# Moving the retention gather matmul of batches 2 and 3 to split float32r operands, with the constant staged, the head scale moved after it, and the schedule shifted one slot

A Trainium2 kernel in raw Bass, reviewed for correctness before it was run.

## The reference

~~~python
import numpy as np
import jax
import jax.numpy as jnp
def _softmax(x, axis=-1):
    return jax.nn.softmax(x, axis=axis)
def _gelu(x):
    return jax.nn.gelu(x, approximate=True)
def _silu(x):
    return jax.nn.silu(x)
def _sigmoid(x):
    return jax.nn.sigmoid(x)
def _layernorm(x, axis=-1, eps=1e-05):
    m = jnp.mean(x, axis=axis, keepdims=True)
    v = jnp.var(x, axis=axis, keepdims=True)
    return (x - m) / jnp.sqrt(v + eps)
def _scatter_add(tgt, idx, src, axis=0):
    return tgt.at[idx].add(src)
def _segment_sum(src, seg, n):
    return jax.ops.segment_sum(src, seg, n)
kernel_name = 'mk_adaln_d1_jaxref_r8_784c1a'
def setup_inputs(seed: int=0):
    np.random.seed(seed)
    _w = jnp.asarray
    def _L0_attn_setup():
        import jax, jax.numpy as jnp
        import numpy as np
        EMBED_DIM = 128
        NUM_HEADS = 16
        HEAD_DIM = EMBED_DIM // NUM_HEADS
        SCALING = HEAD_DIM ** (-0.5)
        EPS = 1e-05
        def _rope(seq_len):
            inv_freq = 1.0 / 10000.0 ** (jnp.arange(0, HEAD_DIM, 2, dtype=jnp.float32) / HEAD_DIM)
            freqs = jnp.arange(seq_len, dtype=jnp.float32)[:, None] * inv_freq[None, :]
            emb = jnp.concatenate([freqs, freqs], axis=-1)
            return (jnp.cos(emb), jnp.sin(emb))
        def _rotate(x, cos, sin):
            d = x.shape[-1]
            x1, x2 = (x[..., :d // 2], x[..., d // 2:])
            rotated = jnp.concatenate([-x2, x1], axis=-1)
            return x * cos + rotated * sin
        key = jax.random.key(seed)
        ks = jax.random.split(key, 6)
        B, S, D = (2, 256, EMBED_DIM)
        scale = D ** (-0.5)
        return {'x': jax.random.normal(ks[0], (B, S, D), jnp.float32), 'Wq': jax.random.normal(ks[1], (D, D), jnp.float32) * scale, 'Wk': jax.random.normal(ks[2], (D, D), jnp.float32) * scale, 'Wv': jax.random.normal(ks[3], (D, D), jnp.float32) * scale, 'Wg': jax.random.normal(ks[4], (D, D), jnp.float32) * scale, 'Wo': jax.random.normal(ks[5], (D, D), jnp.float32) * scale, 'gn_w': jnp.ones((D,), jnp.float32), 'gn_b': jnp.zeros((D,), jnp.float32)}
    _L0_attn_in = _L0_attn_setup()
    def _L0_ffn_setup():
        import jax, jax.numpy as jnp
        import numpy as np
        DIM = 128
        HID = 256
        OUT = 128
        NE = 8
        TOPK = 2
        def _xavier(key, shape):
            fan_in, fan_out = (shape[-2], shape[-1])
            lim = jnp.sqrt(6.0 / (fan_in + fan_out))
            return jax.random.uniform(key, shape, jnp.float32, -lim, lim)
        key = jax.random.key(seed)
        ks = jax.random.split(key, 8)
        X = jax.random.normal(ks[0], (4, 128, DIM), jnp.float32)
        W1 = _xavier(ks[1], (NE, DIM, HID))
        W3 = _xavier(ks[2], (NE, DIM, HID))
        W2 = _xavier(ks[3], (NE, HID, OUT))
        b1 = jnp.zeros((NE, HID), jnp.float32)
        b3 = jnp.zeros((NE, HID), jnp.float32)
        b2 = jnp.zeros((NE, OUT), jnp.float32)
        Wg = _xavier(ks[4], (DIM, NE))
        bg = jnp.zeros((NE,), jnp.float32)
        Wf = _xavier(ks[5], (OUT, OUT))
        bf = jnp.zeros((OUT,), jnp.float32)
        return {'X': X, 'W1': W1, 'b1': b1, 'W3': W3, 'b3': b3, 'W2': W2, 'b2': b2, 'Wg': Wg, 'bg': bg, 'Wf': Wf, 'bf': bf}
    _L0_ffn_in = _L0_ffn_setup()
    _L0_c = _w((lambda *s: np.random.randn(*s).astype(np.float32) * 0.05)(4, 128))
    _L0_wmod = _w((lambda *s: np.random.randn(*s).astype(np.float32) * 0.05)(128, 6 * 128) * 128 ** (-0.5))
    _d = {'L0_attn_x': _L0_attn_in['x'], 'L0_attn_Wq': _L0_attn_in['Wq'], 'L0_attn_Wk': _L0_attn_in['Wk'], 'L0_attn_Wv': _L0_attn_in['Wv'], 'L0_attn_Wg': _L0_attn_in['Wg'], 'L0_attn_Wo': _L0_attn_in['Wo'], 'L0_attn_gn_w': _L0_attn_in['gn_w'], 'L0_attn_gn_b': _L0_attn_in['gn_b'], 'L0_ffn_W1': _L0_ffn_in['W1'], 'L0_ffn_b1': _L0_ffn_in['b1'], 'L0_ffn_W3': _L0_ffn_in['W3'], 'L0_ffn_b3': _L0_ffn_in['b3'], 'L0_ffn_W2': _L0_ffn_in['W2'], 'L0_ffn_b2': _L0_ffn_in['b2'], 'L0_ffn_Wg': _L0_ffn_in['Wg'], 'L0_ffn_bg': _L0_ffn_in['bg'], 'L0_ffn_Wf': _L0_ffn_in['Wf'], 'L0_ffn_bf': _L0_ffn_in['bf'], 'L0_c': _L0_c, 'L0_wmod': _L0_wmod}
    _x0 = _d['L0_attn_x']
    _d['L0_attn_x'] = jax.random.normal(jax.random.fold_in(jax.random.key(seed), 1), (4, 512, 128), dtype=_x0.dtype)
    del _x0
    return _d
def reference(L0_attn_x, L0_attn_Wq, L0_attn_Wk, L0_attn_Wv, L0_attn_Wg, L0_attn_Wo, L0_attn_gn_w, L0_attn_gn_b, L0_ffn_W1, L0_ffn_b1, L0_ffn_W3, L0_ffn_b3, L0_ffn_W2, L0_ffn_b2, L0_ffn_Wg, L0_ffn_bg, L0_ffn_Wf, L0_ffn_bf, L0_c, L0_wmod):
    def _L0_attn_ref(x, Wq, Wk, Wv, Wg, Wo, gn_w, gn_b):
        import jax, jax.numpy as jnp
        import numpy as np
        EMBED_DIM = 128
        NUM_HEADS = 16
        HEAD_DIM = EMBED_DIM // NUM_HEADS
        SCALING = HEAD_DIM ** (-0.5)
        EPS = 1e-05
        def _rope(seq_len):
            inv_freq = 1.0 / 10000.0 ** (jnp.arange(0, HEAD_DIM, 2, dtype=jnp.float32) / HEAD_DIM)
            freqs = jnp.arange(seq_len, dtype=jnp.float32)[:, None] * inv_freq[None, :]
            emb = jnp.concatenate([freqs, freqs], axis=-1)
            return (jnp.cos(emb), jnp.sin(emb))
        def _rotate(x, cos, sin):
            d = x.shape[-1]
            x1, x2 = (x[..., :d // 2], x[..., d // 2:])
            rotated = jnp.concatenate([-x2, x1], axis=-1)
            return x * cos + rotated * sin
        B, S, D = x.shape
        H, Dh = (NUM_HEADS, HEAD_DIM)
        def split_heads(t):
            return t.reshape(B, S, H, Dh).transpose(0, 2, 1, 3)
        q = split_heads(x @ Wq.T)
        k = split_heads(x @ Wk.T)
        v = split_heads(x @ Wv.T)
        cos, sin = _rope(S)
        q = _rotate(q, cos, sin)
        k = _rotate(k, cos, sin)
        retention = jnp.einsum('bhsd,bhtd->bhst', q, k) * SCALING
        gammas = 1.0 - 2.0 ** (-5.0 - jnp.arange(H, dtype=jnp.float32))
        diff = jnp.arange(S)[:, None] - jnp.arange(S)[None, :]
        causal = diff >= 0
        decay = jnp.where(causal, gammas[:, None, None] ** jnp.maximum(diff, 0).astype(jnp.float32), 0.0)
        retention = retention * decay[None]
        out = jnp.einsum('bhst,bhtd->bhsd', retention, v)
        out = out.transpose(0, 2, 1, 3).reshape(B * S, H, Dh)
        mean = out.mean(axis=-1, keepdims=True)
        var = out.var(axis=-1, keepdims=True)
        out = (out - mean) * jax.lax.rsqrt(var + EPS)
        out = out * gn_w.reshape(H, Dh) + gn_b.reshape(H, Dh)
        out = out.reshape(B, S, D)
        gate = jax.nn.silu(x @ Wg.T)
        return gate * out @ Wo.T
    def _L0_ffn_ref(X, W1, b1, W3, b3, W2, b2, Wg, bg, Wf, bf):
        import jax, jax.numpy as jnp
        import numpy as np
        DIM = 128
        HID = 256
        OUT = 128
        NE = 8
        TOPK = 2
        def _xavier(key, shape):
            fan_in, fan_out = (shape[-2], shape[-1])
            lim = jnp.sqrt(6.0 / (fan_in + fan_out))
            return jax.random.uniform(key, shape, jnp.float32, -lim, lim)
        gating = jax.nn.softmax(X @ Wg + bg, axis=-1)
        top_k_indices = jnp.argsort(gating, axis=-1)[..., -TOPK:]
        h1 = jnp.einsum('bsd,edh->bseh', X, W1) + b1
        h3 = jnp.einsum('bsd,edh->bseh', X, W3) + b3
        h = jax.nn.silu(h1 * h3)
        expert_outputs = jnp.einsum('bseh,eho->bseo', h, W2) + b2
        topk_out = jnp.take_along_axis(expert_outputs, top_k_indices[..., None], axis=2)
        topk_w = jnp.take_along_axis(gating, top_k_indices, axis=-1)
        mixed = jnp.sum(topk_w[..., None] * topk_out, axis=2)
        return mixed @ Wf + bf
    x = L0_attn_x
    mod = (_silu(L0_c) @ L0_wmod).reshape(L0_c.shape[0], 6, 1, -1)
    sa, ca, ga, sb, cb, gb = (mod[:, 0], mod[:, 1], mod[:, 2], mod[:, 3], mod[:, 4], mod[:, 5])
    ga = (2 * (ga >= 0) - 1) * jnp.maximum(jnp.abs(ga), 0.25)
    gb = (2 * (gb >= 0) - 1) * jnp.maximum(jnp.abs(gb), 0.25)
    h = _layernorm(x, axis=-1) * (1 + ca) + sa
    x = x + ga * _L0_attn_ref(h, L0_attn_Wq, L0_attn_Wk, L0_attn_Wv, L0_attn_Wg, L0_attn_Wo, L0_attn_gn_w, L0_attn_gn_b)
    h = _layernorm(x, axis=-1) * (1 + cb) + sb
    x = x + gb * _L0_ffn_ref(h, L0_ffn_W1, L0_ffn_b1, L0_ffn_W3, L0_ffn_b3, L0_ffn_W2, L0_ffn_b2, L0_ffn_Wg, L0_ffn_bg, L0_ffn_Wf, L0_ffn_bf)
    return x
_drawn_inputs = setup_inputs
def setup_inputs(seed=0):
    import zlib
    import numpy as np
    out = dict(_drawn_inputs(seed))
    spreads = {'L0_attn_gn_w': (1.0, 0.2),
     'L0_attn_gn_b': (0.0, 0.537),
     'L0_ffn_b1': (0.0, 0.8),
     'L0_ffn_b3': (0.0, 0.8),
     'L0_ffn_b2': (0.0, 0.634),
     'L0_ffn_bg': (0.0, 0.8),
     'L0_ffn_bf': (0.0, 0.298)}
    factors = {}
    for name, (base, spread) in spreads.items():
        noise = np.random.default_rng([zlib.crc32(name.encode()), seed]).standard_normal(out[name].shape)
        drawn = base * np.exp(spread * noise) if base else spread * noise
        out[name] = jnp.asarray(drawn.astype(out[name].dtype))
    for name, factor in factors.items():
        out[name] = (out[name] * factor).astype(out[name].dtype)
    return out
~~~

## The kernel before

This version passed the check below.

Parts that the change does not touch are left out, as marked.

~~~python
from contextlib import ExitStack
import numpy as np
import concourse.bass as bass
from concourse import mybir
F32 = mybir.dt.float32
F32R = mybir.dt.float32r
ALU = mybir.AluOpType
ACT = mybir.ActivationFunctionType
AX = mybir.AxisListType
P = 128
NB = 4
S = 512
C = S // P
D = 128
H = 16
DH = D // H
NE = 8
HID = 256
KB = HID // P
EPS = 1e-5
TOPK = 2
U = NE * KB
WK, WKR, WQ, WQR, WG, WV = range(6)
SA, CA, SB, CB = range(4)
GA, GB = range(2)
def shape_constants():
    inv_freq = (np.float32(1.0) / np.float32(10000.0) ** (np.arange(0, DH, 2, dtype=np.float32) / np.float32(DH))).astype(np.float32)
    freqs = np.arange(S, dtype=np.float32)[:, None] * inv_freq[None, :]
    emb = np.concatenate([freqs, freqs], axis=-1).astype(np.float64)
    sign = np.where(np.arange(DH) < DH // 2, -1.0, 1.0)
    cos = np.tile(np.cos(emb).T, (H, 1)).astype(np.float32)
    sin = np.tile((np.sin(emb) * sign).T, (H, 1)).astype(np.float32)
    gamma = np.repeat(1.0 - 2.0 ** (-5.0 - np.arange(H)), DH)[:, None].astype(np.float32)
    scale = DH ** -0.5
    row_head, row_dim = np.divmod(np.arange(D), DH)
    gather = np.zeros((D, DH, D))
    for dv in range(DH):
        same = row_head[:, None] == row_head[None, :]
        gather[:, dv, :] = same * ((row_dim[None, :] == dv) - 1.0 / DH) * scale
    mean = (row_head[:, None] == np.arange(H)[None, :]) / DH
    ident = np.eye(P)
    later = np.tile((np.arange(NE)[None, :] > np.arange(NE)[:, None]).reshape(1, -1), (P, 1))
    parts = [ident, cos, sin, mean, gamma, later, gather.reshape(D, -1)]
    return np.ascontiguousarray(np.concatenate(parts, axis=1), dtype=np.float32)
CONST_WIDTHS = [P, S, S, H, 1, NE * NE, DH * D]
CONST_AT = [sum(CONST_WIDTHS[:i]) for i in range(len(CONST_WIDTHS) + 1)]
def build(nc, x, w_att, wo_t, gn, w1, b1_t, w3, b3_t, w2_t, b2_t, wg, bg, wf, bf, c_t, wmod, consts, out):
    with ExitStack() as ctx:
        def sb(name, *shape, dt=F32):
            return ctx.enter_context(nc.sbuf_tensor(name, [P, *shape], dt))
        def sem(name):
            return ctx.enter_context(nc.semaphore(name))
        cst = sb("cst", CONST_AT[-1])
        ident, cos, sin, mean16, gamma, later, gather = [cst[:, a:b] for a, b in zip(CONST_AT, CONST_AT[1:])]
        gather = gather.rearrange("p (v d) -> p v d", v=DH)
        later = later.rearrange("p (i j) -> p i j", i=NE)
        wat = sb("wat", 6, D)
        wat_hi = sb("wat_hi", 6, D, dt=F32R)
        wat_lo = sb("wat_lo", 6, D, dt=F32R)
        wv_hi = sb("wv_hi", DH, H, DH, dt=F32R)
        wv_lo = sb("wv_lo", DH, H, DH, dt=F32R)
        wo_sb = sb("wo_sb", D)
        gn_sb = sb("gn_sb", 2)
        w13 = sb("w13", 2, NE, HID)
        w13_hi = sb("w13_hi", 2, NE, HID, dt=F32R)
        w13_lo = sb("w13_lo", 2, NE, HID, dt=F32R)
        b13 = sb("b13", 2, U)
        w2f = sb("w2f", U, D)
        b2f = sb("b2f", D)
        b2_sb = sb("b2_sb", NE)
        wg_sb = sb("wg_sb", NE)
        bg_bc = sb("bg_bc", NE)
        wf_sb = sb("wf_sb", D)
# ... lines 74 to 89 left out
        h_hi = sb("h_hi", 2, S, dt=F32R)
        h_lo = sb("h_lo", 2, S, dt=F32R)
        rope = sb("rope", 4, S)
        khat = sb("khat", 2, S)
        qhat = sb("qhat", 2, S)
        gate = sb("gate", 2, S)
        kv = sb("kv", 2, S)
        state = sb("state", 3, S)
        qs = sb("qs", 3, S)
        o_sb = sb("o_sb", S)
        o_sq = sb("o_sq", S)
        gsd = sb("gsd", C * H)
        grs = sb("grs", C * H)
        grs_bc = sb("grs_bc", C, D)
        z1 = sb("z1", S)
        z3 = sb("z3", S)
        att = sb("att", C, D)
        x2 = sb("x2", 2, C, D)
        x2f = sb("x2f", 2, C, D)
        h2_t = sb("h2_t", S)
        h2_hi = sb("h2_hi", 2, S, dt=F32R)
        h2_lo = sb("h2_lo", 2, S, dt=F32R)
        lg = sb("lg", 3, C, NE)
        lmax = sb("lmax", C)
        lsum = sb("lsum", C)
        lrec = sb("lrec", C)
        prob = sb("prob", 2, C, NE)
        cmp = sb("cmp", 5, C, NE, NE)
        rank = sb("rank", C, NE)
        gw = sb("gw", 2, C, NE)
        gw_t = sb("gw_t", S)
        stage = w13[:].rearrange("p w e h -> p (w e h)").rearrange("p (n s) -> p n s", s=S)
        h1b, hu, hs = stage[:, 0:2], stage[:, 2:4], stage[:, 4:8]
        yg = sb("yg", 2, C, D)
        acc = sb("acc", 2, C, D)
        ffg = sb("ffg", C, D)
        g_rep = x2f
        w2_half = [buf[:].rearrange("p n c d -> p (n c) d") for buf in (acc, yg)]
        ps = ctx.enter_context(nc.psum_tensor("ps", [P, 8, S], F32))
# ... lines 129 to 131 left out
        def tile(ap, c):
            return ap[:, c * P:(c + 1) * P]
        def by_head(w):
            return w[:, WV].bitcast(F32).rearrange("p (h v) -> p h v", h=H).unsqueeze(3).to_broadcast([P, H, DH, DH])
        x_in = [sem(f"x_in{b}") for b in range(NB)]
        wat_in, cst_in, gather_in, ct_in, mod_in, w13_in, w2_in, small_in = map(sem, ["wat_in", "cst_in", "gather_in", "ct_in", "mod_in", "w13_in", "w2_in", "small_in"])
        eps_set = sem("eps_set")
        sct_ready, mod_ps, mod_ready, gcol_steps, grep_ready, gmod_ps, gmod_ready, gbbf_ready = map(sem, [
            "sct_ready", "mod_ps", "mod_ready", "gcol_steps", "grep_ready", "gmod_ps", "gmod_ready", "gbbf_ready"])
        wv_ready = sem("wv_ready")
        wat_hi_ready, wat_lo_ready, w13_hi_ready, w13_lo_ready = map(sem, ["wat_hi_ready", "wat_lo_ready", "w13_hi_ready", "w13_lo_ready"])
        ln_chain = [sem("ln1_chain"), sem("ln2_chain")]
        sd_ready = [sem("sd1_ready"), sem("sd2_ready")]
        xn_ready = [sem("xn1_ready"), sem("xn2_ready")]
        xt_ps = sem("xt_ps")
        h_ready, h_hi_ready, h_lo_ready = map(sem, ["h_ready", "h_hi_ready", "h_lo_ready"])
        k_ps, q_ps, g_ps, rope_k, rope_q, khat_ready, qhat_ready, gate_ready = map(sem, [
            "k_ps", "q_ps", "g_ps", "rope_k", "rope_q", "khat_ready", "qhat_ready", "gate_ready"])
        v_ps, kv_ready, state_ready, qs_ready, o_step = map(sem, ["v_ps", "kv_ready", "state_ready", "qs_ready", "o_step"])
        osb_ready, osq_ready, var_ps, gsd_ready, grs_ready, grsbc_ready, grst_ps = map(sem, [
            "osb_ready", "osq_ready", "var_ps", "gsd_ready", "grs_ready", "grsbc_ready", "grst_ps"])
        z1_ready, z3_ready, wo_ps, att_ready, x2_ready, x2f_ready = map(sem, [
            "z1_ready", "z3_ready", "wo_ps", "att_ready", "x2_ready", "x2f_ready"])
        x2t_ps, h2_ready, h2_hi_ready, h2_lo_ready = map(sem, ["x2t_ps", "h2_ready", "h2_hi_ready", "h2_lo_ready"])
        lg_ps, lg_steps, exp_ready, ahead_ready, gw_ready, gwt_ps, gwt_ready, b2_ps, acc_set = map(sem, [
            "lg_ps", "lg_steps", "exp_ready", "ahead_ready", "gw_ready", "gwt_ps", "gwt_ready", "b2_ps", "acc_set"])
        h1_ps, h3_ps, h1b_ready, hu_ready, hs_ready, y_ps, yg_ready, acc_step = map(sem, [
            "h1_ps", "h3_ps", "h1b_ready", "hu_ready", "hs_ready", "y_ps", "yg_ready", "acc_step"])
        w2f_ps, w2f_ready, b2f_ps, b2f_ready, ffg_ready, res_ready, stored = map(sem, [
            "w2f_ps", "w2f_ready", "b2f_ps", "b2f_ready", "ffg_ready", "res_ready", "stored"])
        LN1, NRM1, HT, PK, PQ, PG, DV0 = -2, -1, 0, 1, 2, 3, 4
        SQ = DV0 + DH + 1
        VAR, RSD, RST, WO, NRM2, LN2, LOG, TOP, RANK, GWT, B2 = [SQ + i for i in (1, 2, 6, 7, 8, 9, 10, 11, 12, 13, 14)]
        BACK = [U * b - LOG for b in range(NB)]
        FRONT = [BACK[0] + RST - RSD - 1, -12, BACK[2], BACK[3]]
        SUM = U + 4
        DOWN = 3
        SLOTS = range(FRONT[0] + LN1, NB * U + SUM - U + 1)
        FUSE = -5
        FUSED = S // D
        ON_VECTOR = 3
        SPLIT_HI = FRONT[0] + PG
        SPLIT_LO = [FRONT[0] + DV0+8] * ON_VECTOR + [FRONT[0] + DV0+1 + 2 * i for i in range(NE - ON_VECTOR)]
# ... lines 175 to 180 left out
        BANK = {"H10": H1[0], "H11": H1[1], "H30": H3[0], "H31": H3[1], "Y": Y, "O": O, "V": V, "M": M}
        K_BANKS, Q_BANKS = (("H10", "H11"), ("M", "V")), (("H30", "H31"), ("M", "V"))
        AHEAD = 2
        def v_bank(b, v):
            return "Y" if b < AHEAD and v % 2 else "V"
        def each_pair(b):
            pr = prob[:, b % 2]
            return pr.unsqueeze(2).to_broadcast([P, C, NE, NE]), pr.unsqueeze(3).to_broadcast([P, C, NE, NE])
        block = ctx.enter_context(nc.Block())
        @block.sync
        def _(sp):
            sp.dma_start(xs[:, 0], x[0].rearrange("(c p) d -> p c d", p=P)).then_inc(x_in[0], 16)
            sp.dma_start(wat[:], w_att).then_inc(wat_in, 16)
            sp.dma_start(cst[:, :CONST_AT[-2]], consts[:, :CONST_AT[-2]]).then_inc(cst_in, 16)
            sp.dma_start(gather, consts[:, CONST_AT[-2]:].rearrange("p (v d) -> p v d", v=DH)).then_inc(gather_in, 16)
            for dst, src in enumerate((w1, w3)):
                sp.dma_start(w13[:, dst], src.rearrange("e d h -> d e h")).then_inc(w13_in, 16)
            for b in range(1, NB):
                sp.dma_start(xs[:, b], x[b].rearrange("(c p) d -> p c d", p=P)).then_inc(x_in[b], 16)
            sp.dma_start(wo_sb[:], wo_t).then_inc(small_in, 16)
            sp.dma_start(gn_sb[:], gn).then_inc(small_in, 16)
            sp.dma_start(wg_sb[:], wg).then_inc(small_in, 16)
            sp.dma_start(bg_bc[:], bg.to_broadcast([P, NE])).then_inc(small_in, 16)
            sp.dma_start(b2_sb[:], b2_t).then_inc(small_in, 16)
            sp.dma_start(wf_sb[:], wf).then_inc(small_in, 16)
            sp.dma_start(bf_bc[:], bf.to_broadcast([P, D])).then_inc(small_in, 16)
            sp.dma_start(b13[:, 0], b1_t).then_inc(small_in, 16)
            sp.dma_start(b13[:, 1], b3_t).then_inc(small_in, 16)
            for n, half in enumerate(w2_half):
                sp.dma_start(half, w2_t[:, n * U // 2:(n + 1) * U // 2, :]).then_inc(w2_in, 16)
            for b in range(NB):
                sp.wait_ge(res_ready, b + 1)
                sp.dma_start(out[b].rearrange("(c p) d -> p c d", p=P), x2f[:, b % 2]).then_inc(stored, 16)
            sp.wait_ge(stored, 16 * NB)
        SMALL = 9 * 16
        LG = 9
        LNC = 2 * C + 1
        @block.tensor
        def _(pe):
# ... lines 220 to 229 left out
            for i, j in ((SA, 0), (CA, 1), (SB, 3), (CB, 4), (4 + GA, 2), (4 + GB, 5)):
                mm = nc.tensor.matmul(M[:, i * NB:(i + 1) * NB], wmod_sb[:, j, :], sct[:], start=True, stop=True)
            mm.then_inc(mod_ps, 1)
            reader["M"] = (mod_ready, 3)
            def project(bank, w, b):
                return split3(bank, wat_hi[:, w], wat_lo[:, w], h_hi[:, b % 2], h_lo[:, b % 2])
            def gate_rows(name, j):
                take(name)
                for row in range(NB):
                    mm = nc.tensor.matmul(tile(BANK[name], row), g_rep[:, j, row, :], ident, start=True, stop=True)
                mm.then_inc(gmod_ps, 1)
                reader[name] = (gmod_ready, j + 1)
            for g in SLOTS:
# ... lines 243 to 289 left out
                if (b := at(g, LN2)) is not None:
                    pe.wait_ge(xn_ready[1], C * (b + 1))
                    take("M")
                    for c in range(C):
                        mm = nc.tensor.transpose(tile(M, c), xn[:, 1, c, :], ident)
                    mm.then_inc(x2t_ps, 1)
                    reader["M"] = (h2_ready, b + 1)
                if (b := at(g, LOG)) is not None:
                    pe.wait_ge(h2_ready, b + 1)
                    take("M")
                    for c in range(C):
                        mm = nc.tensor.matmul(M[:, c * NE:(c + 1) * NE], tile(h2_t, c), wg_sb[:], start=True, stop=True)
                    mm.then_inc(lg_ps, 1)
                    reader["M"] = (lg_steps, LG * b + 1)
                if (b := at(g, GWT)) is not None:
                    pe.wait_ge(gw_ready, b + 1)
                    take("M")
                    for c in range(C):
                        mm = nc.tensor.transpose(tile(M[0:NE], c), gw[:, b % 2, c, :], ident)
                    mm.then_inc(gwt_ps, 1)
                    reader["M"] = (gwt_ready, b + 1)
                if (b := at(g, B2)) is not None:
# ... lines 312 to 315 left out
                    for c in range(C):
                        mm = nc.tensor.matmul(tile(M, c), tile(gw_t[0:NE], c), b2f[0:NE, :], start=True, stop=True)
                    mm.then_inc(b2_ps, 1)
                    reader["M"] = (acc_set, b + 1)
                if (n := g - FUSE) in range(U // FUSED):
                    if n == 0:
                        pe.wait_ge(w2_in, 32)
                        pe.wait_ge(small_in, SMALL)
                    name = ("H10", "H30", "H11", "H31")[n]
                    take(name)
                    for i in range(FUSED):
                        unit = n * FUSED + i
                        mm = nc.tensor.matmul(tile(BANK[name], i), w2_half[unit // (U // 2)][:, unit % (U // 2), :], wf_sb[:], start=True, stop=True)
                    mm.then_inc(w2f_ps, 1)
                    reader[name] = (w2f_ready, n + 1)
                    if n == 0:
                        take("M")
                        nc.tensor.matmul(M[0:NE, 0:D], b2_sb[:], wf_sb[:], start=True, stop=True).then_inc(b2f_ps, 1)
                        reader["M"] = (b2f_ready, 1)
                if (b := at(g, PG)) is not None:
                    take("V")
                    project(V, WG, b).then_inc(g_ps, 1)
                    reader["V"] = (gate_ready, b + 1)
                for v in range(DH + 2):
                    if (b := at(g, DV0 + v)) is not None:
                        if v < DH:
                            name = v_bank(b, v)
                            take(name)
                            rep = [w[:, v].rearrange("p h d -> p (h d)") for w in (wv_hi, wv_lo)]
                            if b == 0 and v == 0:
                                pe.wait_ge(wv_ready, 2)
                            split3(BANK[name], rep[0], rep[1], h_hi[:, b % 2], h_lo[:, b % 2]).then_inc(v_ps, 1)
                            reader[name] = (kv_ready, DH * b + v + 1)
                        if b == 0 and v == 1:
                            gate_rows("M", GB)
                        if v >= 2:
                            if v == 2:
                                take("O")
                            if b == 0 and v == 2:
                                pe.wait_ge(gather_in, 16)
                            n = DH * b + v - 2
                            pe.wait_ge(qs_ready, n + 1)
                            nc.tensor.matmul(O, gather[:, v - 2, :], qs[:, n % 3], start=(v == 2), stop=(v == DH + 1)).then_inc(o_step, 1)
                            if v == DH + 1:
                                reader["O"] = (osb_ready, b + 1)
                if 0 <= g < NB * U:
                    b, u = divmod(g, U)
                    e, k = divmod(u, KB)
                    if u == 0:
                        pe.wait_ge(h2_lo_ready, b + 1)
                        pe.wait_ge(h2_hi_ready, b + 1)
                    if g == 0:
                        pe.wait_ge(w13_hi_ready, NE)
# ... lines 369 to 380 left out
                if g >= DOWN and (g - DOWN) % KB == 0 and (ex := (g - DOWN) // KB) < NB * NE:
# ... lines 382 to 387 left out
                    for c in range(C):
                        for k in range(KB):
                            mm = nc.tensor.matmul(tile(Y, c), tile(hs[:, (KB * ex + k) % 4], c), w2f[:, (ex % NE) * KB + k, :],
                                                  start=(k == 0), stop=(k == KB - 1))
                    mm.then_inc(y_ps, 1)
        @block.vector
        def _(dve):
# ... lines 395 to 403 left out
            def normalise(src, b, which):
# ... lines 405 to 408 left out
                for c in range(C):
                    nc.vector.tensor_scalar(xn[:, which, c, :], src[:, c, :], mo[:, c, 0:1], r[:, c:c + 1],
                                            ALU.subtract, ALU.mult).then_inc(xn_ready[which], 1)
            nc.vector.memset(eps[:], EPS).then_inc(eps_set, 1)
            for g in SLOTS:
                if 1 <= g < NB * U + 1:
                    n = g - 1
                    if n == 0:
                        dve.wait_ge(small_in, SMALL)
                    dve.wait_ge(h3_ps, n + 1)
                    dve.wait_ge(h1b_ready, n + 1)
                    if n >= 2:
                        dve.wait_ge(hs_ready, n - 1)
                    nc.vector.scalar_tensor_tensor(hu[:, n % 2], H3[n % 2], b13[:, 1, n % U:n % U + 1], h1b[:, n % 2],
                                                   ALU.add, ALU.mult).then_inc(hu_ready, 1)
                if g > DOWN and (g - DOWN - 1) % KB == 0 and (ex := (g - DOWN - 1) // KB) < NB * NE:
                    b, e = divmod(ex, NE)
# ... lines 426 to 428 left out
                    if ex >= 2:
                        dve.wait_ge(acc_step, ex - 1)
                    nc.vector.tensor_tensor(yg[:, ex % 2], tiled(Y), gw[:, b % 2, :, e:e + 1].to_broadcast([P, C, D]), ALU.mult).then_inc(yg_ready, 1)
                if (b := closing(g, SUM)) is not None:
                    dve.wait_ge(acc_step, NE * (b + 1))
                    nc.vector.tensor_tensor(ffg[:], acc[:, b % 2], gmod[:, GB, b:b + 1, :].to_broadcast([P, C, D]), ALU.mult).then_inc(ffg_ready, 1)
                    dve.wait_ge(ffg_ready, b + 1)
                    dve.wait_ge(x2f_ready, b + 1)
                    nc.vector.tensor_tensor(x2f[:, b % 2], ffg[:], x2f[:, b % 2], ALU.add).then_inc(res_ready, 1)
                if (b := at(g, HT)) is not None:
                    if b == 0:
                        dve.wait_ge(mod_ready, 2)
                    dve.wait_ge(xt_ps, b + 1)
                    nc.vector.tensor_scalar(h_t[:], M, mod[:, CA, b:b + 1], mod[:, SA, b:b + 1], ALU.mult, ALU.add).then_inc(h_ready, 1)
                    dve.wait_ge(h_ready, b + 1)
                    if b >= 2:
                        dve.wait_ge(v_ps, DH * (b - 1))
                    nc.vector.tensor_copy(h_hi[:, b % 2], h_t[:]).then_inc(h_hi_ready, 1)
                    dve.wait_ge(h_hi_ready, b + 1)
                    nc.vector.tensor_tensor(h_lo[:, b % 2], h_t[:], h_hi[:, b % 2].bitcast(F32), ALU.subtract).then_inc(h_lo_ready, 1)
                for step, names, done, read, used, part in ((PK, K_BANKS, k_ps, rope_k, khat_ready, 0), (PQ, Q_BANKS, q_ps, rope_q, qhat_ready, 2)):
                    if (b := at(g, step)) is not None:
                        if b == 0:
                            dve.wait_ge(cst_in, 16)
                        if b >= 1:
                            dve.wait_ge(used, b)
                        for i, tab in enumerate((cos, sin)):
                            dve.wait_ge(done, 2 * b + i + 1)
                            nc.vector.tensor_tensor(rope[:, part + i], BANK[names[b >= AHEAD][i]], tab, ALU.mult).then_inc(read, 1)
                if at(g, VAR) == 0:
                    dve.wait_ge(small_in, SMALL)
                for e in range(ON_VECTOR):
                    if g == SPLIT_LO[e]:
                        dve.wait_ge(w13_hi_ready, e + 1)
                        nc.vector.tensor_tensor(w13_lo[:, :, e], w13[:, :, e], w13_hi[:, :, e].bitcast(F32), ALU.subtract).then_inc(w13_lo_ready, 1)
                if (b := at(g, RST)) is not None:
                    dve.wait_ge(grst_ps, b + 1)
                    dve.wait_ge(osb_ready, b + 1)
                    nc.vector.tensor_tensor(z1[:], M, o_sb[:], ALU.mult).then_inc(z1_ready, 1)
                    dve.wait_ge(z1_ready, b + 1)
                    dve.wait_ge(gate_ready, b + 1)
                    if b >= 1:
                        dve.wait_ge(wo_ps, b)
                    nc.vector.scalar_tensor_tensor(z3[:], z1[:], gn_sb[:, 1:2], gate[:, b % 2], ALU.add, ALU.mult).then_inc(z3_ready, 1)
                if (b := at(g, WO)) is not None:
                    dve.wait_ge(wo_ps, b + 1)
                    dve.wait_ge(gmod_ready, 2)
                    nc.vector.tensor_tensor(att[:], tiled(M), gmod[:, GA, b:b + 1, :].to_broadcast([P, C, D]), ALU.mult).then_inc(att_ready, 1)
                    dve.wait_ge(att_ready, b + 1)
                    if b >= 2:
# ... lines 479 to 482 left out
                if (b := at(g, LN2)) is not None:
                    dve.wait_ge(x2t_ps, b + 1)
                    if b >= 1:
                        dve.wait_ge(lg_ps, b)
                    nc.vector.tensor_scalar(h2_t[:], M, mod[:, CB, b:b + 1], mod[:, SB, b:b + 1], ALU.mult, ALU.add).then_inc(h2_ready, 1)
                    dve.wait_ge(h2_ready, b + 1)
                    if b >= 2:
                        dve.wait_ge(h3_ps, U * (b - 1))
                    nc.vector.tensor_copy(h2_hi[:, b % 2], h2_t[:]).then_inc(h2_hi_ready, 1)
                    dve.wait_ge(h2_hi_ready, b + 1)
                    nc.vector.tensor_tensor(h2_lo[:, b % 2], h2_t[:], h2_hi[:, b % 2].bitcast(F32), ALU.subtract).then_inc(h2_lo_ready, 1)
                if (b := at(g, LOG)) is not None:
                    k = LG * b
# ... lines 496 to 500 left out
                    dve.wait_ge(lg_steps, k + 2)
                    nc.vector.tensor_tensor(lg[:, 1], lg[:, 0], over(lmax[:]), ALU.subtract).then_inc(lg_steps, 1)
                if (b := at(g, B2)) is not None:
                    dve.wait_ge(b2_ps, b + 1)
# ... lines 505 to 530 left out
                if (b := at(g, NRM1)) is not None:
# ... lines 532 to 534 left out
                    if b == 0:
# ... lines 536 to 548 left out
                        dve.wait_ge(gcol_steps, 3)
                        nc.vector.scalar_tensor_tensor(gcol[:, 4], gcol[:, 3], 0.25, gcol[:, 2], ALU.max, ALU.mult).then_inc(gcol_steps, 1)
                if (b := at(g, RSD)) is not None:
                    dve.wait_ge(gsd_ready, b + 1)
# ... lines 553 to 558 left out
                if (b := at(g, TOP)) is not None:
# ... lines 560 to 564 left out
                    dve.wait_ge(lg_steps, k + 5)
                    nc.vector.tensor_tensor(prob[:, b % 2], lg[:, 2], over(lrec[:]), ALU.mult).then_inc(lg_steps, 1)
                    dve.wait_ge(lg_steps, k + 6)
                    if b >= 1:
                        dve.wait_ge(ahead_ready, 2 * b)
                    nc.vector.tensor_tensor(cmp[:, 0], *each_pair(b), ALU.is_equal).then_inc(lg_steps, 1)
                    nc.vector.tensor_tensor(cmp[:, 1], *each_pair(b), ALU.is_gt).then_inc(lg_steps, 1)
                if (b := at(g, RANK)) is not None:
                    k = LG * b
                    dve.wait_ge(ahead_ready, 2 * b + 2)
                    nc.vector.tensor_reduce(rank[:], cmp[:, 3], AX.X, ALU.add).then_inc(lg_steps, 1)
                    dve.wait_ge(lg_steps, k + 9)
                    if b >= 2:
                        dve.wait_ge(yg_ready, NE * (b - 1))
                    nc.vector.scalar_tensor_tensor(gw[:, b % 2], rank[:], float(TOPK), prob[:, b % 2], ALU.is_lt, ALU.mult).then_inc(gw_ready, 1)
        @block.scalar
        def _(act):
            act.dma_start(ct_sb[:], c_t).then_inc(ct_in, 16)
            act.dma_start(wmod_sb[:], wmod.rearrange("p (j d) -> p j d", d=D)).then_inc(mod_in, 16)
            act.wait_ge(ct_in, 16)
            nc.scalar.activation(sct[:], ct_sb[:], ACT.Silu).then_inc(sct_ready, 1)
            def deviation(b, which):
                act.wait_ge(ln_chain[which], LNC * b + 2 * C)
                nc.scalar.activation(sd[:, b % 2, which], mv[:, b % 2, which, :, 1], ACT.Sqrt, bias=eps[:]).then_inc(sd_ready[which], 1)
            for g in SLOTS:
                if (b := at(g, NRM1)) is not None:
                    if b == 0:
                        act.wait_ge(eps_set, 1)
                    deviation(b, 0)
                if (b := at(g, NRM2)) is not None:
                    deviation(b, 1)
                if (b := at(g, TOP)) is not None:
                    act.wait_ge(lg_steps, LG * b + 3)
                    nc.scalar.activation(lg[:, 2], lg[:, 1], ACT.Exp).then_inc(exp_ready, 1)
                if 1 <= g < NB * U + 1:
                    n = g - 1
                    if n == 0:
                        act.wait_ge(small_in, SMALL)
                    act.wait_ge(h1_ps, n + 1)
                    if n >= 2:
                        act.wait_ge(hu_ready, n - 1)
                    nc.scalar.activation(h1b[:, n % 2], H1[n % 2], ACT.Identity, bias=b13[:, 0, n % U:n % U + 1]).then_inc(h1b_ready, 1)
                if 2 <= g < NB * U + 2:
                    n = g - 2
                    act.wait_ge(hu_ready, n + 1)
                    if n >= 4:
                        act.wait_ge(y_ps, (n - 4) // KB + 1)
                    nc.scalar.activation(hs[:, n % 4], hu[:, n % 2], ACT.Silu).then_inc(hs_ready, 1)
                if g == FRONT[0] + NRM1:
                    act.wait_ge(wat_in, 16)
                    nc.scalar.activation(wat_hi[:], wat[:], ACT.Copy).then_inc(wat_hi_ready, 1)
                    act.wait_ge(wat_hi_ready, 1)
                    nc.scalar.activation(wv_hi[:].rearrange("p v h k -> p h v k"), by_head(wat_hi), ACT.Copy).then_inc(wv_ready, 1)
                if g == FRONT[0] + HT:
                    act.wait_ge(gcol_steps, 4)
                    nc.scalar.activation(g_rep[:], gcol[:, 4].unsqueeze(3).to_broadcast([P, 2, NB, P]), ACT.Copy).then_inc(grep_ready, 1)
                for step, j, bank in ((PK, GA, O), (DV0 + 1, GB, M)):
                    if at(g, step) == 0:
                        act.wait_ge(gmod_ps, j + 1)
                        nc.scalar.activation(gmod[:, j], tiled(bank), ACT.Copy).then_inc(gmod_ready, 1)
                if (b := at(g, PG)) is not None:
                    act.wait_ge(g_ps, b + 1)
                    if b >= 2:
                        act.wait_ge(z3_ready, b - 1)
                    nc.scalar.activation(gate[:, b % 2], V, ACT.Silu).then_inc(gate_ready, 1)
                if g == SPLIT_HI:
                    act.wait_ge(w13_in, 32)
                    for e in range(NE):
                        nc.scalar.activation(w13_hi[:, :, e], w13[:, :, e], ACT.Copy).then_inc(w13_hi_ready, 1)
                if (b := at(g, SQ)) is not None:
                    if b == 0:
                        act.wait_ge(small_in, SMALL)
                    act.wait_ge(o_step, DH * (b + 1))
                    if b >= 1:
                        act.wait_ge(z1_ready, b)
                        act.wait_ge(var_ps, b)
                    nc.scalar.activation(o_sq[:], O, ACT.Square).then_inc(osq_ready, 1)
                    nc.scalar.activation(o_sb[:], O, ACT.Copy, scale=gn_sb[:, 0:1]).then_inc(osb_ready, 1)
                if (b := at(g, VAR)) is not None:
                    act.wait_ge(var_ps, b + 1)
                    if b >= 1:
                        act.wait_ge(grs_ready, b)
                    nc.scalar.activation(gsd[:], M[:, 0:C * H], ACT.Sqrt, bias=eps[:]).then_inc(gsd_ready, 1)
                if (b := at(g, GWT)) is not None:
                    act.wait_ge(gwt_ps, b + 1)
                    if b >= 1:
                        act.wait_ge(b2_ps, b)
                    nc.scalar.activation(gw_t[0:NE], M[0:NE], ACT.Copy).then_inc(gwt_ready, 1)
                if (n := g - FUSE) in range(U // FUSED):
                    act.wait_ge(w2f_ps, n + 1)
                    bank = (H1[0], H3[0], H1[1], H3[1])[n]
                    nc.scalar.activation(w2f[:, n * FUSED:(n + 1) * FUSED], tiled(bank), ACT.Copy).then_inc(w2f_ready, 1)
                    if n == 0:
                        act.wait_ge(b2f_ps, 1)
                        nc.scalar.activation(b2f[0:NE], M[0:NE, 0:D], ACT.Copy).then_inc(b2f_ready, 1)
        @block.gpsimd
        def _(pool):
            for g in SLOTS:
                if (b := at(g, PK)) is not None:
                    pool.wait_ge(rope_k, 2 * b + 2)
                    if b >= 2:
                        pool.wait_ge(kv_ready, DH * (b - 1))
                    nc.gpsimd.tensor_tensor(khat[:, b % 2], rope[:, 0], rope[:, 1], ALU.add).then_inc(khat_ready, 1)
                if g == FRONT[0] + PK:
                    pool.wait_ge(wat_lo_ready, 1)
                    nc.gpsimd.tensor_scalar(wv_lo[:].rearrange("p v h k -> p h v k"), by_head(wat_lo), 1.0, 0.0, ALU.mult, ALU.add).then_inc(wv_ready, 1)
                if (b := at(g, PQ)) is not None:
                    pool.wait_ge(rope_q, 2 * b + 2)
                    nc.gpsimd.tensor_tensor(qhat[:, b % 2], rope[:, 2], rope[:, 3], ALU.add).then_inc(qhat_ready, 1)
                for v in range(1, DH + 1):
                    if (b := at(g, DV0 + v)) is not None:
                        n = DH * b + v - 1
                        pool.wait_ge(state_ready, n + 1)
                        if v == 1:
                            pool.wait_ge(qhat_ready, b + 1)
                        if n >= 3:
                            pool.wait_ge(o_step, n - 2)
                        nc.gpsimd.tensor_tensor(qs[:, n % 3], state[:, n % 3], qhat[:, b % 2], ALU.mult).then_inc(qs_ready, 1)
                for e in range(ON_VECTOR, NE):
                    if g == SPLIT_LO[e]:
                        pool.wait_ge(w13_hi_ready, e + 1)
                        nc.gpsimd.tensor_tensor(w13_lo[:, :, e], w13[:, :, e], w13_hi[:, :, e].bitcast(F32), ALU.subtract).then_inc(w13_lo_ready, 1)
                if (b := at(g, NRM2)) is not None:
                    if b == 0:
                        pool.wait_ge(small_in, SMALL)
                        pool.wait_ge(gmod_ready, 2)
                        nc.gpsimd.tensor_tensor(gb_bf[:], gmod[:, GB], bf_bc[:].unsqueeze(1).to_broadcast([P, NB, D]), ALU.mult).then_inc(gbbf_ready, 1)
                        pool.wait_ge(gbbf_ready, 1)
                    pool.wait_ge(x2_ready, b + 1)
                    if b >= 2:
                        pool.wait_ge(stored, 16 * (b - 1))
                    nc.gpsimd.tensor_tensor(x2f[:, b % 2], x2[:, b % 2], gb_bf[:, b:b + 1, :].to_broadcast([P, C, D]), ALU.add).then_inc(x2f_ready, 1)
                if (b := at(g, TOP)) is not None:
                    pool.wait_ge(lg_steps, LG * b + 7)
                    if b >= 1:
                        pool.wait_ge(lg_steps, LG * b)
                    nc.gpsimd.tensor_tensor(cmp[:, 2], cmp[:, 0], later.unsqueeze(1).to_broadcast([P, C, NE, NE]), ALU.mult).then_inc(ahead_ready, 1)
                    pool.wait_ge(ahead_ready, 2 * b + 1)
                    pool.wait_ge(lg_steps, LG * b + 8)
                    nc.gpsimd.tensor_tensor(cmp[:, 3], cmp[:, 2], cmp[:, 1], ALU.add).then_inc(ahead_ready, 1)
                if g > DOWN and (g - DOWN - 1) % KB == 0 and (ex := (g - DOWN - 1) // KB) < NB * NE:
                    b = ex // NE
                    pool.wait_ge(yg_ready, ex + 1)
                    if ex % NE == 0:
                        pool.wait_ge(acc_set, b + 1)
                    else:
                        pool.wait_ge(acc_step, ex)
                    nc.gpsimd.tensor_tensor(acc[:, b % 2], acc[:, b % 2], yg[:, ex % 2], ALU.add).then_inc(acc_step, 1)
def kernel(**inputs):
    import concourse.bacc as bacc
# ... lines 715 to 734 left out
    args = [nc.dram_tensor(k, v.shape, mybir.dt.from_np(v.dtype), kind="ExternalInput").ap() for k, v in arrays.items()]
    args.append(nc.dram_tensor("out", (NB, S, D), F32, kind="ExternalOutput").ap())
# ... lines 737 to 740 left out
~~~

## The change

The change makes the per-head gather matmul cheaper where it runs beside the FFN. The 1/sqrt(DH) factor leaves the gather matrix, so its entries become 7/8, -1/8 and 0, exact in float32r. The factor is applied instead in the Square activation and in a pre-scaled group-norm weight `gn_scale`. For batches 2 and 3 ScalarE rounds each `qs` to `qs_hi`, GpSimd forms `qs_lo`, and two float32r matmuls accumulate into `O`, one slot later than before. SBUF for the new buffers comes partly from staging the gather constant in `cmp` and trimming that buffer from five planes to four.

~~~diff
--- before.py
+++ after.py
@@ -30,38 +30,39 @@
     sign = np.where(np.arange(DH) < DH // 2, -1.0, 1.0)
     cos = np.tile(np.cos(emb).T, (H, 1)).astype(np.float32)
     sin = np.tile((np.sin(emb) * sign).T, (H, 1)).astype(np.float32)
     gamma = np.repeat(1.0 - 2.0 ** (-5.0 - np.arange(H)), DH)[:, None].astype(np.float32)
-    scale = DH ** -0.5
     row_head, row_dim = np.divmod(np.arange(D), DH)
     gather = np.zeros((D, DH, D))
     for dv in range(DH):
         same = row_head[:, None] == row_head[None, :]
-        gather[:, dv, :] = same * ((row_dim[None, :] == dv) - 1.0 / DH) * scale
+        gather[:, dv, :] = same * ((row_dim[None, :] == dv) - 1.0 / DH)
     mean = (row_head[:, None] == np.arange(H)[None, :]) / DH
     ident = np.eye(P)
     later = np.tile((np.arange(NE)[None, :] > np.arange(NE)[:, None]).reshape(1, -1), (P, 1))
     parts = [ident, cos, sin, mean, gamma, later, gather.reshape(D, -1)]
     return np.ascontiguousarray(np.concatenate(parts, axis=1), dtype=np.float32)
 CONST_WIDTHS = [P, S, S, H, 1, NE * NE, DH * D]
+SCALING = DH ** -0.5
 CONST_AT = [sum(CONST_WIDTHS[:i]) for i in range(len(CONST_WIDTHS) + 1)]
 def build(nc, x, w_att, wo_t, gn, w1, b1_t, w3, b3_t, w2_t, b2_t, wg, bg, wf, bf, c_t, wmod, consts, out):
     with ExitStack() as ctx:
         def sb(name, *shape, dt=F32):
             return ctx.enter_context(nc.sbuf_tensor(name, [P, *shape], dt))
         def sem(name):
             return ctx.enter_context(nc.semaphore(name))
-        cst = sb("cst", CONST_AT[-1])
-        ident, cos, sin, mean16, gamma, later, gather = [cst[:, a:b] for a, b in zip(CONST_AT, CONST_AT[1:])]
-        gather = gather.rearrange("p (v d) -> p v d", v=DH)
+        cst = sb("cst", CONST_AT[-2])
+        ident, cos, sin, mean16, gamma, later = [cst[:, a:b] for a, b in zip(CONST_AT[:-1], CONST_AT[1:-1])]
+        gather = sb("gather", DH, D, dt=F32R)
         later = later.rearrange("p (i j) -> p i j", i=NE)
         wat = sb("wat", 6, D)
         wat_hi = sb("wat_hi", 6, D, dt=F32R)
         wat_lo = sb("wat_lo", 6, D, dt=F32R)
         wv_hi = sb("wv_hi", DH, H, DH, dt=F32R)
         wv_lo = sb("wv_lo", DH, H, DH, dt=F32R)
         wo_sb = sb("wo_sb", D)
         gn_sb = sb("gn_sb", 2)
+        gn_scale = sb("gn_scale", 1)
         w13 = sb("w13", 2, NE, HID)
         w13_hi = sb("w13_hi", 2, NE, HID, dt=F32R)
         w13_lo = sb("w13_lo", 2, NE, HID, dt=F32R)
         b13 = sb("b13", 2, U)
@@ -95,8 +96,10 @@
         gate = sb("gate", 2, S)
         kv = sb("kv", 2, S)
         state = sb("state", 3, S)
         qs = sb("qs", 3, S)
+        qs_hi = sb("qs_hi", 2, S, dt=F32R)
+        qs_lo = sb("qs_lo", 2, S, dt=F32R)
         o_sb = sb("o_sb", S)
         o_sq = sb("o_sq", S)
         gsd = sb("gsd", C * H)
         grs = sb("grs", C * H)
@@ -113,9 +116,10 @@
         lmax = sb("lmax", C)
         lsum = sb("lsum", C)
         lrec = sb("lrec", C)
         prob = sb("prob", 2, C, NE)
-        cmp = sb("cmp", 5, C, NE, NE)
+        cmp = sb("cmp", 4, C, NE, NE)
+        gather_stage = cmp[:].rearrange("p n c i j -> p (n c i j)")
         rank = sb("rank", C, NE)
         gw = sb("gw", 2, C, NE)
         gw_t = sb("gw_t", S)
         stage = w13[:].rearrange("p w e h -> p (w e h)").rearrange("p (n s) -> p n s", s=S)
@@ -137,18 +141,18 @@
         wat_in, cst_in, gather_in, ct_in, mod_in, w13_in, w2_in, small_in = map(sem, ["wat_in", "cst_in", "gather_in", "ct_in", "mod_in", "w13_in", "w2_in", "small_in"])
         eps_set = sem("eps_set")
         sct_ready, mod_ps, mod_ready, gcol_steps, grep_ready, gmod_ps, gmod_ready, gbbf_ready = map(sem, [
             "sct_ready", "mod_ps", "mod_ready", "gcol_steps", "grep_ready", "gmod_ps", "gmod_ready", "gbbf_ready"])
-        wv_ready = sem("wv_ready")
+        wv_ready, gather_ready, gn_ready = map(sem, ["wv_ready", "gather_ready", "gn_ready"])
         wat_hi_ready, wat_lo_ready, w13_hi_ready, w13_lo_ready = map(sem, ["wat_hi_ready", "wat_lo_ready", "w13_hi_ready", "w13_lo_ready"])
         ln_chain = [sem("ln1_chain"), sem("ln2_chain")]
         sd_ready = [sem("sd1_ready"), sem("sd2_ready")]
         xn_ready = [sem("xn1_ready"), sem("xn2_ready")]
         xt_ps = sem("xt_ps")
         h_ready, h_hi_ready, h_lo_ready = map(sem, ["h_ready", "h_hi_ready", "h_lo_ready"])
         k_ps, q_ps, g_ps, rope_k, rope_q, khat_ready, qhat_ready, gate_ready = map(sem, [
             "k_ps", "q_ps", "g_ps", "rope_k", "rope_q", "khat_ready", "qhat_ready", "gate_ready"])
-        v_ps, kv_ready, state_ready, qs_ready, o_step = map(sem, ["v_ps", "kv_ready", "state_ready", "qs_ready", "o_step"])
+        v_ps, kv_ready, state_ready, qs_ready, qs_hi_ready, qs_lo_ready, o_step = map(sem, ["v_ps", "kv_ready", "state_ready", "qs_ready", "qs_hi_ready", "qs_lo_ready", "o_step"])
         osb_ready, osq_ready, var_ps, gsd_ready, grs_ready, grsbc_ready, grst_ps = map(sem, [
             "osb_ready", "osq_ready", "var_ps", "gsd_ready", "grs_ready", "grsbc_ready", "grst_ps"])
         z1_ready, z3_ready, wo_ps, att_ready, x2_ready, x2f_ready = map(sem, [
             "z1_ready", "z3_ready", "wo_ps", "att_ready", "x2_ready", "x2f_ready"])
@@ -159,10 +163,10 @@
             "h1_ps", "h3_ps", "h1b_ready", "hu_ready", "hs_ready", "y_ps", "yg_ready", "acc_step"])
         w2f_ps, w2f_ready, b2f_ps, b2f_ready, ffg_ready, res_ready, stored = map(sem, [
             "w2f_ps", "w2f_ready", "b2f_ps", "b2f_ready", "ffg_ready", "res_ready", "stored"])
         LN1, NRM1, HT, PK, PQ, PG, DV0 = -2, -1, 0, 1, 2, 3, 4
-        SQ = DV0 + DH + 1
-        VAR, RSD, RST, WO, NRM2, LN2, LOG, TOP, RANK, GWT, B2 = [SQ + i for i in (1, 2, 6, 7, 8, 9, 10, 11, 12, 13, 14)]
+        SQ = DV0 + DH + 2
+        VAR, RSD, RST, WO, NRM2, LN2, LOG, TOP, RANK, GWT, B2 = [SQ + i for i in (1, 2, 5, 6, 7, 8, 9, 10, 11, 12, 13)]
         BACK = [U * b - LOG for b in range(NB)]
         FRONT = [BACK[0] + RST - RSD - 1, -12, BACK[2], BACK[3]]
         SUM = U + 4
         DOWN = 3
@@ -191,9 +195,9 @@
         def _(sp):
             sp.dma_start(xs[:, 0], x[0].rearrange("(c p) d -> p c d", p=P)).then_inc(x_in[0], 16)
             sp.dma_start(wat[:], w_att).then_inc(wat_in, 16)
             sp.dma_start(cst[:, :CONST_AT[-2]], consts[:, :CONST_AT[-2]]).then_inc(cst_in, 16)
-            sp.dma_start(gather, consts[:, CONST_AT[-2]:].rearrange("p (v d) -> p v d", v=DH)).then_inc(gather_in, 16)
+            sp.dma_start(gather_stage, consts[:, CONST_AT[-2]:]).then_inc(gather_in, 16)
             for dst, src in enumerate((w1, w3)):
                 sp.dma_start(w13[:, dst], src.rearrange("e d h -> d e h")).then_inc(w13_in, 16)
             for b in range(1, NB):
                 sp.dma_start(xs[:, b], x[b].rearrange("(c p) d -> p c d", p=P)).then_inc(x_in[b], 16)
@@ -335,9 +339,9 @@
                 if (b := at(g, PG)) is not None:
                     take("V")
                     project(V, WG, b).then_inc(g_ps, 1)
                     reader["V"] = (gate_ready, b + 1)
-                for v in range(DH + 2):
+                for v in range(DH + 3):
                     if (b := at(g, DV0 + v)) is not None:
                         if v < DH:
                             name = v_bank(b, v)
                             take(name)
@@ -347,17 +351,25 @@
                             split3(BANK[name], rep[0], rep[1], h_hi[:, b % 2], h_lo[:, b % 2]).then_inc(v_ps, 1)
                             reader[name] = (kv_ready, DH * b + v + 1)
                         if b == 0 and v == 1:
                             gate_rows("M", GB)
-                        if v >= 2:
-                            if v == 2:
+                        if v >= 3:
+                            if v == 3:
                                 take("O")
-                            if b == 0 and v == 2:
-                                pe.wait_ge(gather_in, 16)
-                            n = DH * b + v - 2
-                            pe.wait_ge(qs_ready, n + 1)
-                            nc.tensor.matmul(O, gather[:, v - 2, :], qs[:, n % 3], start=(v == 2), stop=(v == DH + 1)).then_inc(o_step, 1)
-                            if v == DH + 1:
+                            if b == 0 and v == 3:
+                                pe.wait_ge(gather_ready, 1)
+                            n = DH * b + v - 3
+                            first, last = v == 3, v == DH + 2
+                            if b < AHEAD:
+                                pe.wait_ge(qs_ready, n + 1)
+                                mm = nc.tensor.matmul(O, gather[:, v - 3, :].bitcast(F32), qs[:, n % 3], start=first, stop=last)
+                            else:
+                                pe.wait_ge(qs_hi_ready, n - DH * AHEAD + 1)
+                                pe.wait_ge(qs_lo_ready, n - DH * AHEAD + 1)
+                                nc.tensor.matmul(O, gather[:, v - 3, :], qs_hi[:, n % 2], start=first, stop=False)
+                                mm = nc.tensor.matmul(O, gather[:, v - 3, :], qs_lo[:, n % 2], start=False, stop=last)
+                            mm.then_inc(o_step, 1)
+                            if last:
                                 reader["O"] = (osb_ready, b + 1)
                 if 0 <= g < NB * U:
                     b, u = divmod(g, U)
                     e, k = divmod(u, KB)
@@ -456,8 +468,11 @@
                             dve.wait_ge(done, 2 * b + i + 1)
                             nc.vector.tensor_tensor(rope[:, part + i], BANK[names[b >= AHEAD][i]], tab, ALU.mult).then_inc(read, 1)
                 if at(g, VAR) == 0:
                     dve.wait_ge(small_in, SMALL)
+                if at(g, DV0 + DH) == 0:
+                    dve.wait_ge(small_in, SMALL)
+                    nc.vector.tensor_scalar(gn_scale[:], gn_sb[:, 0:1], SCALING, None, ALU.mult).then_inc(gn_ready, 1)
                 for e in range(ON_VECTOR):
                     if g == SPLIT_LO[e]:
                         dve.wait_ge(w13_hi_ready, e + 1)
                         nc.vector.tensor_tensor(w13_lo[:, :, e], w13[:, :, e], w13_hi[:, :, e].bitcast(F32), ALU.subtract).then_inc(w13_lo_ready, 1)
@@ -595,8 +610,15 @@
                     deviation(b, 1)
                 if (b := at(g, TOP)) is not None:
                     act.wait_ge(lg_steps, LG * b + 3)
                     nc.scalar.activation(lg[:, 2], lg[:, 1], ACT.Exp).then_inc(exp_ready, 1)
+                for v in range(2, DH + 2):
+                    if (b := at(g, DV0 + v)) is not None and b >= AHEAD:
+                        n = DH * b + v - 2
+                        act.wait_ge(qs_ready, n + 1)
+                        if n >= DH * AHEAD + 2:
+                            act.wait_ge(o_step, n - 1)
+                        nc.scalar.activation(qs_hi[:, n % 2], qs[:, n % 3], ACT.Copy).then_inc(qs_hi_ready, 1)
                 if 1 <= g < NB * U + 1:
                     n = g - 1
                     if n == 0:
                         act.wait_ge(small_in, SMALL)
@@ -626,21 +648,24 @@
                     act.wait_ge(g_ps, b + 1)
                     if b >= 2:
                         act.wait_ge(z3_ready, b - 1)
                     nc.scalar.activation(gate[:, b % 2], V, ACT.Silu).then_inc(gate_ready, 1)
+                if at(g, PQ) == 0:
+                    act.wait_ge(gather_in, 16)
+                    nc.scalar.activation(gather[:].rearrange("p v d -> p (v d)"), gather_stage, ACT.Copy).then_inc(gather_ready, 1)
                 if g == SPLIT_HI:
                     act.wait_ge(w13_in, 32)
                     for e in range(NE):
                         nc.scalar.activation(w13_hi[:, :, e], w13[:, :, e], ACT.Copy).then_inc(w13_hi_ready, 1)
                 if (b := at(g, SQ)) is not None:
                     if b == 0:
-                        act.wait_ge(small_in, SMALL)
+                        act.wait_ge(gn_ready, 1)
                     act.wait_ge(o_step, DH * (b + 1))
                     if b >= 1:
                         act.wait_ge(z1_ready, b)
                         act.wait_ge(var_ps, b)
-                    nc.scalar.activation(o_sq[:], O, ACT.Square).then_inc(osq_ready, 1)
-                    nc.scalar.activation(o_sb[:], O, ACT.Copy, scale=gn_sb[:, 0:1]).then_inc(osb_ready, 1)
+                    nc.scalar.activation(o_sq[:], O, ACT.Square, scale=SCALING).then_inc(osq_ready, 1)
+                    nc.scalar.activation(o_sb[:], O, ACT.Copy, scale=gn_scale[:]).then_inc(osb_ready, 1)
                 if (b := at(g, VAR)) is not None:
                     act.wait_ge(var_ps, b + 1)
                     if b >= 1:
                         act.wait_ge(grs_ready, b)
@@ -676,11 +701,20 @@
                         n = DH * b + v - 1
                         pool.wait_ge(state_ready, n + 1)
                         if v == 1:
                             pool.wait_ge(qhat_ready, b + 1)
-                        if n >= 3:
+                        if n - 3 >= DH * AHEAD:
+                            pool.wait_ge(qs_lo_ready, n - 2 - DH * AHEAD)
+                        elif n >= 3:
                             pool.wait_ge(o_step, n - 2)
                         nc.gpsimd.tensor_tensor(qs[:, n % 3], state[:, n % 3], qhat[:, b % 2], ALU.mult).then_inc(qs_ready, 1)
+                for v in range(2, DH + 2):
+                    if (b := at(g, DV0 + v)) is not None and b >= AHEAD:
+                        n = DH * b + v - 2
+                        pool.wait_ge(qs_hi_ready, n - DH * AHEAD + 1)
+                        if n >= DH * AHEAD + 2:
+                            pool.wait_ge(o_step, n - 1)
+                        nc.gpsimd.tensor_tensor(qs_lo[:, n % 2], qs[:, n % 3], qs_hi[:, n % 2].bitcast(F32), ALU.subtract).then_inc(qs_lo_ready, 1)
                 for e in range(ON_VECTOR, NE):
                     if g == SPLIT_LO[e]:
                         pool.wait_ge(w13_hi_ready, e + 1)
                         nc.gpsimd.tensor_tensor(w13_lo[:, :, e], w13[:, :, e], w13_hi[:, :, e].bitcast(F32), ALU.subtract).then_inc(w13_lo_ready, 1)
~~~

## The check

The check is the build for the chip, then a run in the instruction-level simulator with its race detector on. The run must end, and the outputs must be finite and agree with the reference within bounds. The ways it can end:

A. it passes
B. a data race: two accesses to the same memory (SBUF, PSUM or DRAM) that nothing orders, a PSUM bank conflict among them
C. a semaphore race: a wait that different increments can meet, or an increment or clear that is not ordered with a wait and can change what the wait sees
D. deadlock or hang: instructions wait on each other for ever, whether the build finds the cycle, the simulator stops, or the run times out
E. NaN or inf turns up in an output or on the way
F. wrong values: finite, but they differ from the reference by more than the check allows
G. a read of memory that was never written or still holds another tile's data, or an access out of bounds
H. the build refuses the kernel: no space, an operand or instruction that the hardware rules do not allow, or a check of the builder such as low-precision accumulation
I. the chip stops the program with an error

## The review, before the run

**Schedule numbers.** SQ, VAR and RSD become 14, 15 and 16. RST to B2 stay at 19 to 27. `FRONT[0]` becomes -21, and `BACK` stays -23, -7, 9, 25. Batch 0 runs v=0..10 in slots -17..-7, and batch 1 in slots -8..2.

**M bank, the new coincidence.** Batch 1's VAR moves from slot 2 to slot 3, where batch 0's GWT already is. ScalarE runs VAR before GWT, so TensorE must do the same or the two block each other. TensorE's VAR is not shown. It can only sit in the omitted stretch before LN2, which precedes GWT. GWT's `take("M")` then waits for `gsd_ready` 2, which ScalarE gives earlier in slot 3. The other VAR slots (-6, 24, 40) meet no other M user.

**`qs` ring of three.**
- n=16..18 overwrite slots that matmuls 13..15 read, and wait for `o_step` n-2 = 14..16.
- From n=19, `pool.wait_ge(qs_lo_ready, n - 2 - DH * AHEAD)` asks that lo(n-3) be done. That lo had waited for hi(n-3), so both readers are covered.
- Batches 0 and 1 keep `o_step`. At n=10, slot -5, the wait is for batch 0's last matmul, in slot -7.

**`qs_hi` and `qs_lo` rings of two.** Both writers wait for `o_step` n-1, which means matmul n-2 finished. The first pair, n=16 and 17, needs no wait. TensorE waits for both at n-15, matching one increment per n. Only the second matmul increments `o_step`, so the count stays eight per batch.

**Cycles.** hi(n) is in slot DV0+v. It needs qs(n) from GpSimd slot DV0+v-1 and matmul n-2 from TensorE slot DV0+v-1. lo(n) follows in the same slot, and the matmul comes in the next. Every new wait points to an earlier slot, or to ScalarE's early work in the same slot.

**O bank.** `take("O")` moves to v=3 with the start flag. The hi matmul starts the group, and the lo matmul accumulates with `start=False`. SQ waits for `o_step` 8(b+1), and `osb_ready` frees the bank.

**Gather staging.** `cmp` holds 4·4·8·8 = 1024 floats, equal to DH·D. The DMA is awaited by ScalarE in slot -19, and TensorE waits for `gather_ready` before first use. The first `cmp` write, in TOP at slot 1, follows ScalarE's Exp and is therefore ordered after the copy. Visible uses of `cmp` are planes 0 to 3. The omitted TOP lines match the sum and reciprocal that `lg_steps` counts.

**Layout.** The shortened `zip` gives six slices for six names, and `cst` ends where the first DMA ends.

**`gn_scale`.** VectorE writes it in slot -9 after all nine small DMAs (144). ScalarE waits for `gn_ready` in slot -7.

**Numerics.** `Square` with `scale=SCALING` gives the squared scaled value, and `o_sb` carries SCALING·gn_w. Variance and epsilon therefore keep their meaning. The gather entries are exact. Batches 0 and 1 bitcast to F32 on both operands.

**Types.** ScalarE copies into F32R and GpSimd subtractions into F32R already occur for `wat_hi` and `w13_lo`. The new matmul shapes match those of `split3`.

**Least trusted place: SBUF space.** The change adds 8192 bytes per partition for hi and lo, and takes back 1024 from `cmp`. Summing the declared tensors, with the omitted ones inferred from their uses, gives about 212,300 bytes. The Trainium skill's SBUF page puts usable space near 208 KiB, or 212,992. Padding small tensors to 32 bytes adds about 200 bytes, so it still fits, but narrowly. With five planes in `cmp` it would not, which makes the trim look fitted to the limit.

Chances: A 77%, B 4%, C 1%, D 4%, E 1%, F 3%, G 1%, H 8%, I 1%.

Forecast: A

## The result

The version passed the check.

## Which parts matter

Each of these was run through the same check:

- the change without its part at lines 351 to 599 (from `if v >= 2:`) of the kernel before: was refused by the build ("AssertionError: matmul: lhsT has dtype dt.float32r and rhs dt.float32; when either input is float32 or float32r both must have the same dtype (the compiler back end fails NEFF generation with NCC_IBIR034 "Mixing of 32-bit and non-32-bit Matmult inputs not supported"); tensor_copy one operand into a tile of the other's dtype /   line 753, in kernel: build(nc, *args) /   line 222, in build: @block.tensor")
- the change without its part at lines 630 to 683 (from `if g == SPLIT_HI:`) of the kernel before: deadlocked ("DeadlockException: Deadlock detected! / simulate(): machine quiescent with 7 timeline(s) still parked — deadlock: /   core 0 I-147: parked on SemWait { wait: SyncWait { sync_type: semaphore, id: 122, ant_name: Some("gather_ready"), wait_mode: sem_ge_imm, wait_value: Some(1), wait_reg: None }, receive_overhead_ns: 12 }")

## Why

**Operand types.** `gather` is now a float32r tile. Batches 0 and 1 multiply it with float32 `qs`, through `gather[:, v - 3, :].bitcast(F32)`. Batches 2 and 3 pair it with `qs_hi` and `qs_lo`, both float32r. The run without the part that holds the new TensorE branch decides this. The old matmul met the float32r tile, and the build refused it: "lhsT has dtype dt.float32r and rhs dt.float32". That part also held the `gn_scale` write and the `qs_hi` copy. The build stopped before either could matter.

**Gather staging.** Batch 0 has `FRONT[0]` = -21.
- In slot -19 ScalarE waits for `gather_in`, copies `gather_stage` into `gather` and increments `gather_ready`.
- In slot -14 (v=3) TensorE reaches `pe.wait_ge(gather_ready, 1)`.

The run without the part that holds this copy deadlocked with a wait parked on `gather_ready`. No other line printed increments that semaphore, so the wait could never end. That part also held the SQ edits and the GpSimd edits, whose absence this run does not test separately.

The staging area is `cmp`: 4·4·8·8 = 1024 floats, exactly DH·D. The compares first write it in slot 1.

**`qs`, three slots.** `qs(n)` overwrites `qs(n-3)`.
- For n = 16 to 18 the old reader is a float32 matmul, covered by `pool.wait_ge(o_step, n - 2)`.
- From n = 19 the readers are the hi copy and the lo subtraction. The wait becomes `qs_lo_ready` n-18, which is exactly lo(n-3) done, and lo(n-3) had itself waited for hi(n-3).

Keeping only the wait for hi would leave no wait between lo's read of `qs` and the overwrite; both are GpSimd instructions, so only that engine's program order would be left (not run).

**`qs_hi` and `qs_lo`, two slots.** From n = 18 both writers wait for `o_step` n-1, so matmul n-2 has finished. `qs_hi(n-2)` has a second reader, lo(n-2). It is covered because matmul n-2 waits for `qs_lo_ready`. lo(n) has no wait of its own on `qs_ready`; it gets that order through `qs_hi_ready`, which ScalarE raises after its own wait on `qs_ready`.

**Counts on `o_step`.** In the branch for batches 2 and 3 only the lo matmul's result is bound to `mm` and incremented, so each batch adds eight. `act.wait_ge(o_step, DH * (b + 1))` keeps its meaning. An increment on both matmuls would let SQ read `O` before the sum was complete (not run).

**Accumulation in `O`.** hi carries `start=first`, lo carries `start=False, stop=last`. A start on the first lo would discard the first hi product (not run).

**Scale.** The gather entries are now 7/8, -1/8 and 0. `ACT.Square` with `scale=SCALING` squares the scaled value, so the epsilon is added to the same variance as before. `o_sb` gets SCALING·gn_w through `gn_scale`, written in slot -9 and awaited through `gn_ready` in slot -7. Scaling only one of the two would change the normalised output by a factor of about √8 (not run).

**Slots.** Batch 0's VAR and RSD stay at -6 and -5, because `FRONT[0]` moves from -20 to -21. Batch 1's VAR moves to slot 3, where batch 0's GWT also uses M. The full run ended, so the engines agree on that order, although TensorE's VAR code is not printed.

**Not settled.** The build found room in SBUF, but no run shows the margin. Nor does any run show by how much the values agree, or that the change is faster.

## On a chip

The pass leaves open how the chip rounds in float32r and whether the two-matmul form is faster, since nothing shown measures either. The Trainium skill's PSUM page says a start flag that clears the bits of another group raises no error on the chip and only a comparison finds it, so the result for batches 2 and 3 should be compared there too.

## The review in hindsight

The review was right. What decided it was working each ring in real indices: `qs` changes its wait at n=19, the pair buffers wait for matmul n-2, and only one of the two matmuls increments `o_step`. It also noted the bitcast in batches 0 and 1 and that TensorE waits for `gather_ready`. Its words "on both operands" are loose: both operands are float32 there, but only the gather tile is bitcast, since `qs` is float32 already. The two runs with a part left out stopped at exactly those places.

One step was incomplete. For the two-slot rings it says the writers' wait "means matmul n-2 finished", but it does not name lo(n-2) as a second reader of `qs_hi`. That reader is covered because the matmul waits for `qs_lo_ready`, a line the review cites only for its count.

Its place of least trust was SBUF space, based on a sum with inferred tensor sizes. The build accepted the kernel, and the claim that five planes of `cmp` would not fit was not run.

## What to carry to other kernels

When a matmul operand changes to float32r, check every matmul that still uses the tile: the build refuses a float32r operand beside a float32 one. When a constant is staged and converted on another engine, check that its new semaphore has a producer, or the consumer waits for ever. When a buffer gains a second reader, list all readers per slot and check that the overwrite's wait covers each of them, directly or through a chain.
